# A change to a kernel

A Trainium2 kernel in raw Bass. Each change is traced through the code before it is run; then its result is given, and at the end why.

## The inputs

The reference program's inputs, by name, type and shape:

~~~text
x: float32 [2, 256, 512]
ctx_4096: float32 [2, 512, 512]
L0_attn_norm_w: float32 [512]
L0_attn_in_proj_w: float32 [18560, 512]
L0_attn_conv_w: float32 [10240, 4]
L0_attn_conv_b: float32 [10240]
L0_attn_dt_bias: float32 [128]
L0_attn_A_log: float32 [128]
L0_attn_Dp: float32 [128]
L0_attn_gnorm_w: float32 [8192]
L0_attn_out_proj_w: float32 [512, 8192]
L0_xattn_Wq: float32 [512, 512]
L0_xattn_Wk: float32 [512, 128]
L0_xattn_Wv: float32 [512, 128]
L0_xattn_Wo: float32 [512, 512]
L0_ffn_gate_w: float32 [513, 3]
L0_ffn_gate_b: float32 [3]
L0_ffn_w1: float32 [3, 512, 512]
L0_ffn_b1: float32 [3, 512]
L0_ffn_w2: float32 [3, 512, 512]
L0_ffn_b2: float32 [3, 512]
~~~

## The kernel

This version passes the check below. Parts that the changes do not touch are left out, as marked.

~~~python
from contextlib import ExitStack
import concourse.bass as bass
from concourse import mybir
ALU = mybir.AluOpType
ACT = mybir.ActivationFunctionType
AX = mybir.AxisListType
F32 = mybir.dt.float32
BF16 = mybir.dt.bfloat16
F32R = mybir.dt.float32r
P = 128
NB, SEQ, D = 2, 256, 512
T = NB * SEQ
TT = T // P
KD = D // P
HEADS, HD, GROUPS, NST = 128, 64, 8, 128
DIN = HEADS * HD
TILES = DIN // P
U = TILES // GROUPS
HG = HEADS // GROUPS
KC = 4
GCH = DIN // GROUPS
EPS = 1e-5
EB = SEQ
CS = 512
CT = NB * CS
AH, KVH, AD = 32, 8, 16
REP = AH // KVH
KVW = KVH * AD
SCALE = AD ** -0.5
NE = 3
VIS = int(SEQ * 0.3)
SEL_B = 35
WR = 4
def decoder_program(nc, A):
    with ExitStack() as ctx:
        x_acc = ctx.enter_context(nc.sbuf_tensor("x_acc", [P, TT, D], F32))
        ssm_block(nc, A, x_acc)
        attention_ffn_block(nc, A, x_acc)
def ssm_block(nc, A, x_acc):
    acs_pos = nc.dram_tensor("acs_pos", [3, HEADS, T], BF16).ap()
    acs_neg = nc.dram_tensor("acs_neg", [3, HEADS, T], BF16).ap()
    exp_acs = nc.dram_tensor("exp_acs", [HEADS, NB, P], F32).ap()
    with ExitStack() as ctx:
        def sb(name, shape, dt=F32):
            return ctx.enter_context(nc.sbuf_tensor(name, shape, dt))
        def sem(name):
            return ctx.enter_context(nc.semaphore(name))
        def bank(name):
            return ctx.enter_context(nc.psum_tensor(name, [P, 512], F32))
# ... lines 50 to 94 left out
        minus_half = sb("minus_half", [P, 8])
        ss = sb("ss", [P, TT])
        rs = sb("rs", [P, TT])
        lead = sb("lead", [P, 8])
# ... lines 99 to 112 left out
        rest = m_mat[:, 13, :]
# ... lines 114 to 140 left out
        def p_hid(u):
            return 3 + 2 * u
        def p_gate(u):
            return 4 + 2 * u
        CONSTS = 10
        @block.sync
        def _(sp):
            sp.dma_start(x_tok[:], A["x"]).then_inc(s_x, 16)
            for dst, src in ((ident, "ident"), (causal, "causal"), (norm_w, "norm_w"), (dt_bias, "dt_bias"),
                             (a_log, "a_log")):
                sp.dma_start(dst[:], A[src]).then_inc(s_const, 16)
            sp.dma_start(w_dt, A["w_dt"]).then_inc(s_wdt, 16)
            def load_w(g, u):
                sp.dma_start(w_ring[:, u % WR], A["w_main"][bass.ds(g * U + u, 1)].rearrange(
                    "a p j k o -> (a p) j k o")).then_inc(w_loaded[u % WR], 16)
            def load_bc(g):
                sp.dma_start(w_bc[:], A["w_bc"][bass.ds(g, 1)].rearrange(
                    "a p j k o -> (a p) j k o")).then_inc(wbc_loaded, 16)
            def load_dif(g):
                for r in range(4):
                    for dst, src, row in ((dif_l, acs_neg, 3), (dif_r, acs_pos, 0)):
                        sp.dma_start(dst[32 * r + row:32 * r + row + 3],
                                     src[:, bass.ds(g * HG + r, HG // 4, 4), :]).then_inc(dif_loaded, 16)
            def load_e(g):
                for half in range(2):
                    src = exp_acs[bass.ds(g * HG + half, U, 2)]
                    sp.dma_start(e_bc[half * HD:(half + 1) * HD],
                                 src.unsqueeze(0).to_broadcast([HD, U, NB, P])).then_inc(e_loaded, 16)
            def load_wo(g):
                sp.dma_start(w_out[:], A["w_out"][bass.ds(g, 1)].rearrange(
                    "a p u o -> (a p) u o")).then_inc(wo_loaded, 16)
            load_bc(0)
            for u in range(WR):
                load_w(0, u)
            for dst, src in ((conv_w, "conv_w"), (conv_b, "conv_b"), (d_skip, "d_skip"), (gnorm, "gnorm")):
                sp.dma_start(dst[:], A[src]).then_inc(s_chan, 16)
            load_wo(0)
            sp.wait_ge(vec_step, V["parts"])
            sp.dma_start(acs_pos.rearrange("k h t -> h k t"), parts[:]).then_inc(scratch_out, 16)
            sp.dma_start(acs_neg.rearrange("k h t -> h k t"), nparts[:]).then_inc(scratch_out, 16)
            sp.wait_ge(act_step, S["eT"])
            sp.dma_start(exp_acs.rearrange("h b t -> h (b t)"), eT).then_inc(scratch_out, 16)
            sp.wait_ge(scratch_out, 48)
            sp.wait_ge(pool_step, 3)
            load_dif(0)
            load_e(0)
            with sp.Fori(0, GROUPS - 1) as g:
                sp.wait_ge(proj_ready, PG * g + PCc)
                load_bc(g + 1)
                sp.wait_ge(dif_ready, HG * g + HG)
                load_dif(g + 1)
                for u in range(WR, U):
                    sp.wait_ge(proj_ready, PG * g + p_gate(u - WR))
                    load_w(g, u)
                for u in range(WR):
                    sp.wait_ge(proj_ready, PG * g + p_gate(u + WR))
                    load_w(g + 1, u)
                sp.wait_ge(comb_done, U * g + U + 1)
                load_e(g + 1)
                sp.wait_ge(out_ready, TT * g + TT)
                load_wo(g + 1)
            g = GROUPS - 1
            for u in range(WR, U):
                sp.wait_ge(proj_ready, PG * g + p_gate(u - WR))
                load_w(g, u)
            sp.wait_ge(vec_step, V["ln"])
        @block.gpsimd
        def _(pool):
            nc.gpsimd.memset(dif_l[:], 1.0).then_inc(pool_step, 1)
            nc.gpsimd.memset(dif_r[:], 1.0).then_inc(pool_step, 1)
            nc.gpsimd.memset(minus_half[:], -0.5).then_inc(pool_step, 1)
            pool.wait_ge(pool_step, 3)
            pool.wait_ge(vec_step, V["ms"])
            nc.gpsimd.tensor_tensor(rs[:], ss[:], minus_half[:, 0:TT], ALU.pow).then_inc(pool_step, 1)
            nc.gpsimd.memset(lead[:, 5:6], 0.0).then_inc(gated, 1)
            with pool.Fori(0, GROUPS) as g:
                def decay(u):
                    pool.wait_ge(hc_done, (U + 1) * g + 2 + u)
                    for hh in range(2):
                        ins = nc.gpsimd.tensor_tensor(
                            hcd[:, u % 2, :, hh * HD:(hh + 1) * HD], hc[:, u % 2, 0:TT:2, hh * HD:(hh + 1) * HD],
                            dec_tok[:, :, bass.ds(g * HG + 2 * u + hh, 1)].to_broadcast([P, NB, HD]), ALU.mult)
                    ins.then_inc(hcd_done, 1)
                def mix(u):
                    if u % 2 == 0:
                        pool.wait_ge(exp_done, HG // 4 * g + u // 2 + 1)
                    for h in (2 * u, 2 * u + 1):
                        nc.gpsimd.tensor_tensor(m_mat[:, h, :], m_mat[:, h, :], cb[:], ALU.mult).then_inc(m_done, 1)
                def gated_y(u):
                    pool.wait_ge(comb_done, U * g + u + 1 + 1)
                    late = y_tmp[:, u % 2, :].rearrange("p (b c t) -> p b c t", b=NB, c=2)[:, :, 1, :]
                    nc.gpsimd.tensor_tensor(late, late, off_tmp[:, u % 2], ALU.add).then_inc(yg_done, 1)
                    pool.wait_ge(gate_done, U * g + u + 1 + 1)
                    pool.wait_ge(yg_done, U * g + u + 1)
                    nc.gpsimd.tensor_tensor(yg[:, u, :], y_tmp[:, u % 2, :], gate[:, u % 2, :],
                                            ALU.mult).then_inc(gated, 1)
                    pool.wait_ge(gated, U * g + u + 1 + 1)
                    if u == 0:
                        nc.gpsimd.tensor_tensor(sq_sum[:], yg[:, u, :], yg[:, u, :], ALU.mult).then_inc(sq_done, 2)
                    else:
                        pool.wait_ge(sq_done, 2 * U * g + 2 * u)
                        nc.gpsimd.tensor_tensor(sq[:], yg[:, u, :], yg[:, u, :], ALU.mult).then_inc(sq_done, 1)
                        pool.wait_ge(sq_done, 2 * U * g + 2 * u + 1)
                        nc.gpsimd.tensor_tensor(sq_sum[:], sq_sum[:], sq[:], ALU.add).then_inc(sq_done, 1)
                pool.wait_ge(cb_done, g + 1)
                mix(0)
                decay(0)
                for u in range(1, U):
                    mix(u)
                    decay(u)
                    gated_y(u - 1)
                gated_y(U - 1)
                pool.wait_ge(ms_done, g + 1 + 1)
                nc.gpsimd.tensor_tensor(rstd_g[:], mean_sq[:], minus_half[:, 0:TT], ALU.pow).then_inc(rstd_ready, 1)
            pool.wait_ge(vec_step, V["var"])
            nc.gpsimd.tensor_tensor(rs[:], ss[:], minus_half[:, 0:TT], ALU.pow).then_inc(pool_step, 1)
        @block.scalar
        def _(act):
# ... lines 259 to 278 left out
            for k, s in enumerate((hid_ready, gate_done)):
                nc.scalar.copy(lead[:, 3 + k:4 + k], ones[:, 0:1]).then_inc(s, 1)
            with act.Fori(0, GROUPS) as g:
                def tap(n, wait, slot, col, ps):
                    act.wait_ge(proj_ready, PG * g + wait)
                    if n == 0:
                        act.wait_ge(vec_step, V["start"])
                    act.wait_ge(hid_ready, (U + 2) * g + max(n - 1, 0) + 1)
                    nc.scalar.activation(conv_acc[:, slot, :], ps[:], ACT.Identity, bias=conv_b[:, col],
                                         scale=conv_w[:, col, KC - 1]).then_inc(tap_done, 1)
                def exps(j):
                    act.wait_ge(clamped, HG * g + 4 * j + 4)
                    nc.scalar.activation(m_mat[:, 4 * j:4 * j + 4, :], m_mat[:, 4 * j:4 * j + 4, :], ACT.Exp
                                         ).then_inc(exp_done, 1)
                def silu(n, dst, slot):
                    act.wait_ge(conv_done, (U + 2) * g + n + 1 + 1)
                    nc.scalar.activation(dst, conv_acc[:, slot, :], ACT.Silu).then_inc(hid_ready, 1)
                def silu_gate(u):
                    act.wait_ge(proj_ready, PG * g + p_gate(u))
                    if u < 2:
                        act.wait_ge(gated, U * g + 1)
                    else:
                        act.wait_ge(gated, U * g + u - 1 + 1)
                    nc.scalar.activation(gate[:, u % 2, :], proj_ps[1][:], ACT.Silu).then_inc(gate_done, 1)
                def state_copy(u):
                    act.wait_ge(st_ready, U * g + u + 1)
                    nc.scalar.copy(state[:, u % 2], st_ps[:, 0:NB * P].rearrange("p (b t) -> p b t", b=NB)
                                   ).then_inc(st_copied, 1)
                def scale_wo(u):
                    if u == 0:
                        act.wait_ge(wo_loaded, 16 * g + 16)
                    nc.scalar.activation(w_out[:, u, :], w_out[:, u, :], ACT.Copy,
                                         scale=gnorm[:, bass.ds(g * U + u, 1)]).then_inc(wo_scaled, 1)
                def hid_tile(u):
                    if u < 2:
                        act.wait_ge(comb_done, U * g + 1)
                    else:
                        act.wait_ge(comb_done, U * g + u - 1 + 1)
                    silu(2 + u, hid[:, u % 2, :], u % 2)
# ... lines 318 to 337 left out
        def _(dve):
            n = [0]
            def step(ins, name=None):
                n[0] += 1
                ins.then_inc(vec_step, 1)
                if name:
                    assert V[name] == n[0], (name, n[0])
                dve.wait_ge(vec_step, n[0])
# ... lines 346 to 387 left out
            for k, s in enumerate((conv_done, comb_done, ms_done)):
                nc.vector.memset(lead[:, k:k + 1], 0.0).then_inc(s, 1)
            dve.wait_ge(s_chan, 4 * 16)
            with dve.Fori(0, GROUPS) as g:
# ... lines 392 to 404 left out
                def to_tokens(u):
                    dve.wait_ge(tr_ready, (U + 1) * g + 2 + u)
                    nc.vector.tensor_tensor(
                        hc[:, u % 2].rearrange("p c (h d) -> p c h d", h=2),
                        tr_ps[:].rearrange("p (c h d) -> p c h d", c=TT, h=2),
                        dt_tok[:, :, bass.ds(g * HG + 2 * u, 2)].unsqueeze(3).to_broadcast([P, TT, 2, HD]),
                        ALU.mult).then_inc(hc_done, 1)
                def clamp(h0, h1):
                    for h in range(h0, h1):
                        dve.wait_ge(dif_ready, HG * g + h + 1)
                        nc.vector.tensor_scalar(m_mat[:, h, :], dif_ps[h % 2][:], 0.0, None, ALU.min
                                                ).then_inc(clamped, 1)
# ... lines 417 to 469 left out
        def _(pe):
# ... lines 471 to 493 left out
            with pe.Fori(0, GROUPS) as g:
                def project(ps, w, ks, last):
                    for k in ks:
                        ins = nc.tensor.matmul(ps[:], w[:, k, :], hT[:, k, :], start=k == 0, stop=k == KD - 1)
                    if last:
                        ins.then_inc(proj_ready, 1)
                def hid_proj(u, ks=range(KD)):
                    if 0 in ks:
                        pe.wait_ge(w_loaded[u % WR], 16 * (2 * g + u // WR + 1))
                        pe.wait_ge(conv_done, (U + 2) * g + (u + 2 if u else 1) + 1)
                    project(proj_ps[0], w_ring[:, u % WR, 0], ks, KD - 1 in ks)
                def gate_proj(u, ks=range(KD)):
                    if 0 in ks:
                        if u == 0:
                            pe.wait_ge(conv_done, (U + 2) * g + 2 + 1)
                        else:
                            pe.wait_ge(gate_done, U * g + u + 1)
                    project(proj_ps[1], w_ring[:, u % WR, 1], ks, KD - 1 in ks)
# ... lines 512 to 521 left out
                def transposes(u):
                    pe.wait_ge(hid_ready, (U + 2) * g + 3 + u + 1)
                    pe.wait_ge(hc_done, (U + 1) * g + 1 + u)
                    for c in range(TT):
                        cols = slice(c * P, (c + 1) * P)
                        ins = nc.tensor.transpose(tr_ps[:, cols], hid[:, u % 2, cols], ident[:])
                    ins.then_inc(tr_ready, 1)
# ... lines 529 to 538 left out
                def outputs(u):
# ... lines 540 to 558 left out
                    ins.then_inc(off_ready, 1)
                def out_proj(t, ks):
                    for k in ks:
                        ins = nc.tensor.matmul(out_ps[t][:], yg[:, k, t * P:(t + 1) * P], w_out[:, k, :],
                                               start=k == 0, stop=k == U - 1)
                    if U - 1 in ks:
                        ins.then_inc(out_ready, 1)
# ... lines 566 to 592 left out
                for c in range(TT):
                    cols = slice(c * P, (c + 1) * P)
                    ins = nc.tensor.matmul(y_ps[:, cols], bT[:, cols], cT[:, cols], start=True, stop=True)
                ins.then_inc(cb_ready, 1)
                for u in range(1, U):
# ... lines 598 to 615 left out
                for t in range(TT):
                    ins = nc.tensor.matmul(off_ps[:, t:t + 1], sq_sum[:, t * P:(t + 1) * P], ones[:, 0:1],
                                           start=True, stop=True)
                ins.then_inc(ss_ready, 1)
                out_proj(0, (7,))
# ... lines 621 to 624 left out
                out_proj(3, range(U))
def attention_ffn_block(nc, A, x_acc):
    k_hi_d = nc.dram_tensor("k_hi_d", [P, CT], F32R).ap()
    k_lo_d = nc.dram_tensor("k_lo_d", [P, CT], F32R).ap()
    q_hi_d = nc.dram_tensor("q_hi_d", [KD, P, T], F32R).ap()
    q_lo_d = nc.dram_tensor("q_lo_d", [KD, P, T], F32R).ap()
    with ExitStack() as ctx:
        def sb(name, shape, dt=F32):
            return ctx.enter_context(nc.sbuf_tensor(name, shape, dt))
        def sem(name):
            return ctx.enter_context(nc.semaphore(name))
        max_ps = ctx.enter_context(nc.psum_tensor("max_ps", [P, 2, 512], F32))
        sc_ps = [ctx.enter_context(nc.psum_tensor(f"sc_ps{i}", [P, 2, 512], F32)) for i in range(2)]
        pv_ps = ctx.enter_context(nc.psum_tensor("pv_ps", [P, 512], F32))
        odd_ps = ctx.enter_context(nc.psum_tensor("odd_ps", [P, 512], F32))
        banks = [max_ps[:, 0, :], max_ps[:, 1, :], sc_ps[0][:, 0, :], sc_ps[0][:, 1, :],
                 sc_ps[1][:, 0, :], sc_ps[1][:, 1, :], pv_ps[:], odd_ps[:]]
        ident = sb("ident2", [P, P])
        ctxT = sb("ctxT", [P, KD, CT])
        wk = sb("wk", [P, KD, KVW])
        wv = sb("wv", [P, KD, KVW])
# ... lines 646 to 657 left out
        first = sb("first", [P, P])
        k_hi = sb("k_hi", [P, CT], F32R)
        k_lo = sb("k_lo", [P, CT], F32R)
        v_tok = sb("v_tok", [P, CT // P, KVH, 2 * AD])
        x1T = sb("x1T", [P, KD, T])
        q_hi = sb("q_hi", [P, KD, T], F32R)
        q_lo = sb("q_lo", [P, KD, T], F32R)
        k_st = [sb(f"k_st{i}", [P, CT], F32R) for i in range(2)]
        q_st = [sb(f"q_st{i}", [P, REP // 2, T], F32R) for i in range(2)]
        nmax = sb("nmax", [P, 2, TT, REP])
        m_hi = sb("m_hi", [REP, 2, T], F32R)
        m_lo = sb("m_lo", [REP, 2, T], F32R)
        probs = sb("probs", [P, 2, 2 * 512])
        rden = sb("rden", [P, TT, REP])
        v_kv = [sb(f"v_kv{i}", [P, CT // P, 2 * AD]) for i in range(2)]
        pv = sb("pv", [P, T])
        attn = sb("attn", [P, TT, D])
        attnT = x1T
        x2T = attn
        actT = [ctxT[:, :, 0:T], ctxT[:, :, T:2 * T]]
        bn6 = sb("bn6b", [P, TT, 6])
        mv = sb("mvb", [P, TT, 2])
        var = sb("varb", [P, TT])
        rs = sb("rsb", [P, TT])
        minus_half = sb("minus_halfb", [P, 8])
        lead = sb("leadb", [P, 8])
        asum = sb("asum", [P, TT])
        strength = sb("strength", [P, NB, 2])
# ... lines 686 to 693 left out
        v2 = sb("v2", [P, TT])
        coef = sb("coef", [P, TT, NE])
        coef2 = sb("coef2", [P, TT, NE])
        sel_b = sb("sel_b", [P, NB, 2, NE])
        ctx_in = sem("ctx_in"); wkv_in = sem("wkv_in"); const_in = sem("const_in"); wq_in = sem("wq_in")
        wo_in = sem("wo_in"); w1_in = sem("w1_in"); w2_in = sem("w2_in"); small_in = sem("small_in")
        k_out = sem("k_out"); q_out = sem("q_out"); out_done = sem("out_done2")
        k_done = sem("k_done"); v_done = sem("v_done"); xT_ready = sem("xT_ready"); xT_done = sem("xT_done")
        q_ready = sem("q_ready"); q_hi_done = sem("q_hi_done"); q_lo_done = sem("q_lo_done")
        k_ready = sem("k_ready"); v_ready = sem("v_ready"); k_hi_done = sem("k_hi_done")
        ones_set = sem("ones_set"); halves_set = sem("halves_set")
        st_in = [sem(f"st_in{i}") for i in range(2)]
        row_in = [sem(f"row_in{i}") for i in range(2)]
        smax_ready = sem("smax_ready"); smax_done = sem("smax_done"); mT_ready = sem("mT_ready")
        m_hi_done = sem("m_hi_done"); m_lo_done = sem("m_lo_done")
        sc_ready = sem("sc_ready"); probs_done = sem("probs_done"); pv_ready = sem("pv_ready")
        pv_done = sem("pv_done"); v_slot = sem("v_slot"); pvT_ready = sem("pvT_ready")
        rden_done = sem("rden_done"); attn_done = sem("attn_done")
        aT_ready = sem("aT_ready"); aT_done = sem("aT_done"); o_ready = sem("o_ready")
        ln_step = sem("ln_step"); pow_done = sem("pow_done"); x2_done = sem("x2_done")
# ... lines 714 to 719 left out
        HALF = KVH // 2
        @block.sync
        def _(sp):
            sp.dma_start(ident[:], A["ident"]).then_inc(const_in, 16)
            sp.dma_start(wk[:], A["wk"]).then_inc(wkv_in, 16)
            sp.dma_start(ctxT[:], A["ctxT"]).then_inc(ctx_in, 16)
            sp.dma_start(wv[:], A["wv"]).then_inc(wkv_in, 16)
            sp.dma_start(wq[:], A["wq"]).then_inc(wq_in, 16)
            sp.wait_ge(k_hi_done, NB)
            sp.wait_ge(k_done, NB)
            sp.dma_start(k_hi_d.bitcast(F32), k_hi[:].bitcast(F32)).then_inc(k_out, 16)
            sp.dma_start(k_lo_d.bitcast(F32), k_lo[:].bitcast(F32)).then_inc(k_out, 16)
            sp.wait_ge(q_hi_done, KD)
            sp.wait_ge(q_lo_done, KD)
            sp.dma_start(q_hi_d.rearrange("j p t -> p j t").bitcast(F32), q_hi[:].bitcast(F32)).then_inc(q_out, 16)
            sp.dma_start(q_lo_d.rearrange("j p t -> p j t").bitcast(F32), q_lo[:].bitcast(F32)).then_inc(q_out, 16)
            sp.wait_ge(k_out, 32)
            sp.wait_ge(q_out, 32)
            sp.wait_ge(ones_set, 2)
            k_hi_v, k_lo_v = (k.bitcast(F32).rearrange("(i s d) t -> s i d t", s=2, d=AD) for k in (k_hi_d, k_lo_d))
            q_hi_v, q_lo_v = (q.bitcast(F32).rearrange("j (s m par d) t -> s par j d m t", s=2, par=2, d=AD)
                              for q in (q_hi_d, q_lo_d))
            def load_stacks(i, s):
                for par in range(2):
                    for j, (qs, ks) in enumerate(((q_hi_v, k_hi_v), (q_hi_v, k_lo_v), (q_lo_v, k_hi_v))):
                        r = 64 * par + AD * j
                        sp.dma_start(k_st[s][r:r + AD, :].bitcast(F32),
                                     ks[s, bass.ds(i, 1)].rearrange("a d t -> (a d) t")).then_inc(st_in[s], 16)
                        sp.dma_start(q_st[s][r:r + AD].bitcast(F32),
                                     qs[s, par, bass.ds(i, 1)].rearrange("a d m t -> (a d) m t")
                                     ).then_inc(st_in[s], 16)
            def load_rows(kv, s):
                sp.wait_ge(m_lo_done, kv + 1 + 1)
                for h in range(REP):
                    for row, src in ((3 * AD, m_hi), (3 * AD + 1, m_lo)):
                        r = 64 * (h % 2) + row
                        sp.dma_start(q_st[s][r:r + 1, h // 2, :].bitcast(F32),
                                     src[h:h + 1, s, :].bitcast(F32)).then_inc(row_in[s], 16)
            load_stacks(0, 0)
            load_stacks(0, 1)
            sp.dma_start(wo[:], A["wo"]).then_inc(wo_in, 16)
            for name, dst in (("vision", vision), ("text", text), ("first", first), ("every", every),
                              ("b1", b1), ("gate_w", gate_w)):
                sp.dma_start(dst[:], A[name]).then_inc(small_in, 16)
            sp.dma_start(gate_r[:], A["gate_r"].partition_broadcast(P)).then_inc(small_in, 16)
            sp.dma_start(gate_b[:], A["gate_b"].partition_broadcast(P)).then_inc(small_in, 16)
            sp.dma_start(b2[:], A["b2"].partition_broadcast(P)).then_inc(small_in, 16)
            sp.dma_start(w1[:], A["w1"]).then_inc(w1_in, 16)
            sp.dma_start(w2[:], A["w2"]).then_inc(w2_in, 16)
            load_rows(0, 0)
            with sp.Fori(0, HALF - 1) as i:
                load_rows(2 * i + 1, 1)
                sp.wait_ge(pv_ready, 2 * i + 1)
                load_stacks(i + 1, 0)
                load_rows(2 * i + 2, 0)
                sp.wait_ge(pv_ready, 2 * i + 2)
                load_stacks(i + 1, 1)
            load_rows(KVH - 1, 1)
            sp.wait_ge(ln_done, TT)
            sp.dma_start(A["out"], x_acc[:]).then_inc(out_done, 16)
            sp.wait_ge(out_done, 16)
        @block.gpsimd
        def _(pool):
            nc.gpsimd.memset(minus_half[:], -0.5).then_inc(halves_set, 1)
            pool.wait_ge(halves_set, 1)
            pool.wait_ge(v_done, 3)
            def fill_v(kv, s):
                nc.gpsimd.tensor_copy(v_kv[s][:], v_tok[:, :, bass.ds(kv, 1), :].rearrange("p c a d -> p c (a d)")
                                      ).then_inc(v_slot, 1)
            fill_v(0, 0)
            fill_v(1, 1)
            with pool.Fori(0, HALF - 1) as i:
                pool.wait_ge(pv_ready, 2 * i + 1)
                fill_v(2 * i + 2, 0)
                pool.wait_ge(pv_ready, 2 * i + 2)
                fill_v(2 * i + 3, 1)
            for n in range(2):
                pool.wait_ge(ln_step, 9 * n + 9)
                nc.gpsimd.tensor_tensor(rs[:], var[:], minus_half[:, 0:TT], ALU.pow).then_inc(pow_done, 1)
        @block.scalar
        def _(act):
            act.wait_ge(halves_set, 1)
            for b in range(NB):
                act.wait_ge(k_ready, b + 1)
                nc.scalar.copy(k_hi[:, b * CS:(b + 1) * CS], banks[b]).then_inc(k_hi_done, 1)
            for j in range(KD):
                act.wait_ge(q_ready, j + 1)
                nc.scalar.mul(q_hi[:, j, :], banks[j], SCALE).then_inc(q_hi_done, 1)
            def max_row(kv, s):
                act.wait_ge(mT_ready, kv + 1)
                nc.scalar.copy(m_hi[:, s, :], odd_ps[0:REP, :]).then_inc(m_hi_done, 1)
            def exps(kv, n):
                act.wait_ge(sc_ready, 8 * kv + n + 1)
                nc.scalar.activation(probs[:, n % 2, :], sc_ps[n % 2][:].rearrange("p a k -> p (a k)"), ACT.Exp
                                     ).then_inc(probs_done, 1)
            nc.scalar.copy(lead[:, 4:5], minus_half[:, 0:1]).then_inc(probs_done, 2)
            max_row(0, 0)
            def head(kv, s, more):
                for n in range(8):
                    exps(kv, n)
                act.wait_ge(pv_ready, kv + 1)
                nc.scalar.copy(pv[:], pv_ps[:]).then_inc(pv_done, 1)
                if more:
                    max_row(kv + 1, 1 - s)
            with act.Fori(0, HALF - 1) as i:
                head(2 * i, 0, True)
                head(2 * i + 1, 1, True)
            head(KVH - 2, 0, True)
            head(KVH - 1, 1, False)
            act.wait_ge(soft_in, 1)
            nc.scalar.activation(pe_[:], lg[:], ACT.Exp).then_inc(soft_out, 1)
            act.wait_ge(small_in, 9 * 16)
            for e, func in enumerate((ACT.Tanh, ACT.Gelu, ACT.Silu)):
                for f in range(KD):
                    act.wait_ge(pre_ready, KD * e + f + 1)
                    nc.scalar.activation(actT[e % 2][:, f, :], banks[f], func, bias=b1[:, e, f:f + 1]
                                         ).then_inc(act_done, 1)
        @block.vector
        def _(dve):
            nc.vector.memset(k_st[0][:].bitcast(F32), 1.0).then_inc(ones_set, 1)
            nc.vector.memset(k_st[1][:].bitcast(F32), 1.0).then_inc(ones_set, 1)
            nc.vector.memset(v_tok[:, :, :, AD:2 * AD], 1.0).then_inc(v_done, 1)
            for k, s in enumerate((attn_done, smax_done, m_lo_done)):
                nc.vector.memset(lead[:, k:k + 1], 0.0).then_inc(s, 1)
            for b in range(NB):
                dve.wait_ge(k_hi_done, b + 1)
                cols = slice(b * CS, (b + 1) * CS)
                nc.vector.tensor_tensor(k_lo[:, cols], banks[b], k_hi[:, cols].bitcast(F32), ALU.subtract
                                        ).then_inc(k_done, 1)
            for h in range(2):
                dve.wait_ge(v_ready, h + 1)
                nc.vector.tensor_copy(v_tok[:, 4 * h:4 * h + 4, :, 0:AD],
                                      banks[2 + h].rearrange("p (c k d) -> p c k d", c=4, k=KVH)).then_inc(v_done, 1)
            for k in range(KD):
                dve.wait_ge(xT_ready, k + 1)
                nc.vector.tensor_copy(x1T[:, k, :], banks[4 + k]).then_inc(xT_done, 1)
            for j in range(KD):
                dve.wait_ge(q_hi_done, j + 1)
                nc.vector.scalar_tensor_tensor(q_lo[:, j, :], banks[j], SCALE, q_hi[:, j, :].bitcast(F32),
                                               ALU.mult, ALU.subtract).then_inc(q_lo_done, 1)
            def row_max(kv, s, n):
                dve.wait_ge(smax_ready, 8 * kv + n + 1)
                t, m = n // 2, n % 2
                nc.vector.tensor_reduce(nmax[:, s, t, 2 * m:2 * m + 2], max_ps[:], AX.X, ALU.max, negate=True
                                        ).then_inc(smax_done, 1)
            def max_row(kv, s):
                dve.wait_ge(m_hi_done, kv + 1)
                nc.vector.tensor_tensor(m_lo[:, s, :], odd_ps[0:REP, :], m_hi[:, s, :].bitcast(F32), ALU.subtract
                                        ).then_inc(m_lo_done, 1)
            def normalise(kv):
                dve.wait_ge(pvT_ready, kv + 1)
                out = odd_ps[:].rearrange("p (t h d) -> p t h d", t=TT, h=REP)
                nc.vector.reciprocal(rden[:], out[:, :, :, AD]).then_inc(rden_done, 1)
                dve.wait_ge(rden_done, kv + 1)
                nc.vector.tensor_tensor(
                    attn[:, :, bass.ds(kv * REP * AD, REP * AD)].rearrange("p t (h d) -> p t h d", h=REP),
                    out[:, :, :, 0:AD], rden[:].unsqueeze(3).to_broadcast([P, TT, REP, AD]),
                    ALU.mult).then_inc(attn_done, 1)
            for n in range(8):
                row_max(0, 0, n)
            max_row(0, 0)
            def head(kv, s):
                for n in range(8):
                    row_max(kv + 1, 1 - s, n)
                    if n == 3 and not (isinstance(kv, int) and kv == 0):
                        normalise(kv - 1)
                max_row(kv + 1, 1 - s)
            head(0, 0)
            with dve.Fori(0, HALF - 1) as i:
                head(2 * i + 1, 1)
                head(2 * i + 2, 0)
            normalise(KVH - 2)
            normalise(KVH - 1)
            for k in range(KD):
                dve.wait_ge(aT_ready, k + 1)
                nc.vector.tensor_copy(attnT[:, k, :], banks[k]).then_inc(aT_done, 1)
            def layernorm(n, done):
                at = 9 * n
                for t in range(TT):
# ... lines 899 to 902 left out
                dve.wait_ge(ln_step, at + 2 * TT)
                nc.vector.tensor_scalar(var[:], mv[:, :, 1], EPS, None, ALU.add).then_inc(ln_step, 1)
                dve.wait_ge(pow_done, n + 1)
                for t in range(TT):
# ... lines 907 to 909 left out
            def link(ins):
                c[0] += 1
                ins.then_inc(chain, 1)
                dve.wait_ge(chain, c[0])
# ... lines 914 to 917 left out
            dve.wait_ge(x2_done, TT)
            nc.vector.tensor_reduce(asum[:], x_acc[:], AX.X, ALU.add, apply_absolute_value=True).then_inc(asum_done, 1)
            for k in range(KD):
                dve.wait_ge(x2T_ready, k + 1)
# ... lines 922 to 925 left out
            link(nc.vector.tensor_scalar(strength[:, :, 0], sums[:, :, 0], 1.0 / (VIS * D), 1e-8, ALU.mult, ALU.add))
            link(nc.vector.tensor_scalar(strength[:, :, 1], sums[:, :, 1], 1.0 / ((SEQ - VIS) * D), None, ALU.mult))
            link(nc.vector.reciprocal(ratio[:], strength[:, :, 0]))
            link(nc.vector.tensor_tensor(ratio[:], ratio[:], strength[:, :, 1], ALU.mult))
# ... lines 930 to 976 left out
        def _(pe):
# ... lines 978 to 991 left out
            def turn(src, ready, first_bank):
                for k in range(KD):
                    for t in range(TT):
                        ins = nc.tensor.transpose(banks[first_bank + k][:, t * P:(t + 1) * P],
                                                  src[:, t, k * P:(k + 1) * P], ident[:])
                    ins.then_inc(ready, 1)
# ... lines 998 to 1007 left out
                                           start=k == 0, stop=k == KD - 1)
                ins.then_inc(q_ready, 1)
            pe.wait_ge(q_lo_done, KD)
            def row_scores(kv, s, n, visit):
                t, m = n // 2, n % 2
                if n == 0:
                    pe.wait_ge(st_in[s], 16 * 12 * visit)
                pe.wait_ge(smax_done, 8 * kv + n + 1)
                for par in range(2):
                    rows = slice(64 * par, 64 * par + 3 * AD)
                    ins = nc.tensor.matmul(max_ps[:, par, :], q_st[s][rows, m, t * P:(t + 1) * P],
                                           k_st[s][rows, (t // 2) * CS:(t // 2 + 1) * CS], start=True, stop=True)
                ins.then_inc(smax_ready, 1)
            def max_rows(kv, s):
                pe.wait_ge(smax_done, 8 * kv + 8 + 1)
                pe.wait_ge(m_lo_done, kv + 1)
                if not (isinstance(kv, int) and kv < 2):
                    pe.wait_ge(attn_done, kv - 1 + 1)
                for t in range(TT):
                    ins = nc.tensor.transpose(odd_ps[0:REP, t * P:(t + 1) * P], nmax[:, s, t, :], ident[:])
                ins.then_inc(mT_ready, 1)
            def scores(kv, s, n, visit):
                b, c = divmod(n, CS // P)
                if n == 0:
                    pe.wait_ge(row_in[s], 16 * 8 * visit)
                pe.wait_ge(probs_done, 8 * kv + n - 1 + 2)
                for m in range(REP // 2):
                    for par in range(2):
                        rows = slice(64 * par, 64 * par + 3 * AD + 2)
                        ins = nc.tensor.matmul(sc_ps[n % 2][:, par, m * SEQ:(m + 1) * SEQ],
                                               k_st[s][rows, b * CS + c * P:b * CS + (c + 1) * P],
                                               q_st[s][rows, m, b * SEQ:(b + 1) * SEQ], start=True, stop=True)
                ins.then_inc(sc_ready, 1)
            def values(kv, s, n):
                b, c = divmod(n, CS // P)
                pe.wait_ge(probs_done, 8 * kv + n + 1 + 2)
                if n == 0:
                    pe.wait_ge(v_slot, kv + 1)
                    if not (isinstance(kv, int) and kv == 0):
                        pe.wait_ge(pv_done, kv)
                for h in range(REP):
                    at = (2 * (h % 2) + h // 2) * SEQ
                    ins = nc.tensor.matmul(pv_ps[32 * h:32 * h + 2 * AD, b * SEQ:(b + 1) * SEQ],
                                           v_kv[s][:, b * (CS // P) + c, :], probs[:, n % 2, at:at + SEQ],
                                           start=c == 0, stop=c == CS // P - 1)
                if n == 7:
                    ins.then_inc(pv_ready, 1)
            def turn_pv(kv):
                pe.wait_ge(pv_done, kv + 1)
                for t in range(TT):
                    ins = nc.tensor.transpose(odd_ps[:, t * P:(t + 1) * P], pv[:, t * P:(t + 1) * P], ident[:])
                ins.then_inc(pvT_ready, 1)
            for n in range(8):
                row_scores(0, 0, n, 1)
            max_rows(0, 0)
            def head(kv, s, visit, more=True):
                for n in range(8):
                    if n == 0:
                        scores(kv, s, 0, visit)
                    if more:
                        row_scores(kv + 1, 1 - s, n, visit + s)
                    if n == 1 and not (isinstance(kv, int) and kv == 0):
                        pe.wait_ge(m_lo_done, kv + 2)
                        turn_pv(kv - 1)
                    if n < 7:
                        scores(kv, s, n + 1, visit)
                    values(kv, s, n)
                if more:
                    max_rows(kv + 1, 1 - s)
            head(0, 0, 1)
            with pe.Fori(0, HALF - 1) as i:
                head(2 * i + 1, 1, i + 1)
                head(2 * i + 2, 0, i + 2)
            head(KVH - 1, 1, HALF, False)
            pe.wait_ge(attn_done, KVH - 1 + 1)
            turn_pv(KVH - 1)
            pe.wait_ge(attn_done, KVH + 1)
            turn(attn, aT_ready, 0)
            pe.wait_ge(wo_in, 16)
            pe.wait_ge(aT_done, KD)
            for t in range(TT):
                for k in range(KD):
# ... lines 1090 to 1095 left out
            for b in range(NB):
                for i, parts in enumerate(((vision,), (text, every))):
                    for j, mask in enumerate(parts):
                        at = 2 * b + i
                        ins = nc.tensor.matmul(odd_ps[:, at:at + 1], mask[:], asum[:, 2 * b + j:2 * b + j + 1],
# ... lines 1101 to 1111 left out
            def up(e):
                for f in range(KD):
                    if e:
                        pe.wait_ge(act_done, KD * (e - 1) + f + 1)
                    for k in range(KD):
                        ins = nc.tensor.matmul(banks[f], w1[:, e, k, f * P:(f + 1) * P], x2T[:, k, :],
                                               start=k == 0, stop=k == KD - 1)
                    ins.then_inc(pre_ready, 1)
# ... lines 1120 to 1143 left out
V = {"ms": 2, "xn": 6, "hT0": 8, "hT1": 9, "hT2": 10, "hT3": 11, "u": 12, "dtT": 26, "acs": 32, "parts": 38,
     "start": 40, "var": 49, "ln": 53}
S = {"eT": 10}
E = {"dt": 5, "dt_tr": 6, "dec_tr": 7}
def kernel(**inputs):
# ... lines 1149 to 1152 left out
    def columns(vec, n):
        return np.ascontiguousarray(vec.reshape(n, P).T)
    def weight_tiles(rows):
        n = rows.shape[0] // P
        return rows.reshape(n, P, KD, P).transpose(0, 3, 2, 1)
# ... lines 1158 to 1177 left out
    def rows_k(m):
        return m.reshape(-1, P, m.shape[-1]).transpose(1, 0, 2)
# ... lines 1180 to 1196 left out
    for name, a in parts.items():
        arrays["in_" + name] = np.ascontiguousarray(a)
        aps[name] = nc.dram_tensor("in_" + name, a.shape, F32, kind="ExternalInput").ap()
    aps["out"] = nc.dram_tensor("out_dram", [P, TT, D], F32, kind="ExternalOutput").ap()
# ... lines 1201 to 1205 left out
~~~

## The check

Each version is built for the chip and then run in the instruction-level simulator with its race detector on. The run must end, and the outputs must be finite and agree with the reference within bounds. A version can fail by a data race, a semaphore race, a deadlock, NaN or inf, wrong values, a read of memory that it has not written, or a refusal by the build. The simulator fills memory that was never written with NaN and refuses most reads of bytes that still belong to an earlier tile.

## Change 1, to the kernel above

~~~diff
--- before.py
+++ after.py
@@ -30,6 +30,7 @@
 NE = 3
 VIS = int(SEQ * 0.3)
 SEL_B = 35
+RING = 3
 WR = 4
 def decoder_program(nc, A):
     with ExitStack() as ctx:
@@ -628,6 +629,8 @@
     k_lo_d = nc.dram_tensor("k_lo_d", [P, CT], F32R).ap()
     q_hi_d = nc.dram_tensor("q_hi_d", [KD, P, T], F32R).ap()
     q_lo_d = nc.dram_tensor("q_lo_d", [KD, P, T], F32R).ap()
+    k_stack = nc.dram_tensor("k_stack", [KVH, 3 * AD, CT], F32R).ap().bitcast(F32)
+    q_stack = nc.dram_tensor("q_stack", [2, KVH * REP // 2, 3 * AD, T], F32R).ap().bitcast(F32)
     with ExitStack() as ctx:
         def sb(name, shape, dt=F32):
             return ctx.enter_context(nc.sbuf_tensor(name, shape, dt))
@@ -662,14 +665,14 @@
         x1T = sb("x1T", [P, KD, T])
         q_hi = sb("q_hi", [P, KD, T], F32R)
         q_lo = sb("q_lo", [P, KD, T], F32R)
-        k_st = [sb(f"k_st{i}", [P, CT], F32R) for i in range(2)]
-        q_st = [sb(f"q_st{i}", [P, REP // 2, T], F32R) for i in range(2)]
-        nmax = sb("nmax", [P, 2, TT, REP])
-        m_hi = sb("m_hi", [REP, 2, T], F32R)
-        m_lo = sb("m_lo", [REP, 2, T], F32R)
+        k_st = [sb(f"k_st{i}", [P, CT], F32R) for i in range(RING)]
+        q_st = [sb(f"q_st{i}", [P, REP // 2, T], F32R) for i in range(RING)]
+        nmax = sb("nmax", [P, RING, TT, REP])
+        m_hi = sb("m_hi", [REP, RING, T], F32R)
+        m_lo = sb("m_lo", [REP, RING, T], F32R)
         probs = sb("probs", [P, 2, 2 * 512])
         rden = sb("rden", [P, TT, REP])
-        v_kv = [sb(f"v_kv{i}", [P, CT // P, 2 * AD]) for i in range(2)]
+        v_kv = [sb(f"v_kv{i}", [P, CT // P, 2 * AD]) for i in range(RING)]
         pv = sb("pv", [P, T])
         attn = sb("attn", [P, TT, D])
         attnT = x1T
@@ -697,13 +700,13 @@
         sel_b = sb("sel_b", [P, NB, 2, NE])
         ctx_in = sem("ctx_in"); wkv_in = sem("wkv_in"); const_in = sem("const_in"); wq_in = sem("wq_in")
         wo_in = sem("wo_in"); w1_in = sem("w1_in"); w2_in = sem("w2_in"); small_in = sem("small_in")
-        k_out = sem("k_out"); q_out = sem("q_out"); out_done = sem("out_done2")
+        k_out = sem("k_out"); stacked = sem("stacked"); q_out = sem("q_out"); out_done = sem("out_done2")
         k_done = sem("k_done"); v_done = sem("v_done"); xT_ready = sem("xT_ready"); xT_done = sem("xT_done")
         q_ready = sem("q_ready"); q_hi_done = sem("q_hi_done"); q_lo_done = sem("q_lo_done")
         k_ready = sem("k_ready"); v_ready = sem("v_ready"); k_hi_done = sem("k_hi_done")
         ones_set = sem("ones_set"); halves_set = sem("halves_set")
-        st_in = [sem(f"st_in{i}") for i in range(2)]
-        row_in = [sem(f"row_in{i}") for i in range(2)]
+        st_in = [sem(f"st_in{i}") for i in range(RING)]
+        row_in = [sem(f"row_in{i}") for i in range(RING)]
         smax_ready = sem("smax_ready"); smax_done = sem("smax_done"); mT_ready = sem("mT_ready")
         m_hi_done = sem("m_hi_done"); m_lo_done = sem("m_lo_done")
         sc_ready = sem("sc_ready"); probs_done = sem("probs_done"); pv_ready = sem("pv_ready")
@@ -734,29 +737,34 @@
             sp.dma_start(q_hi_d.rearrange("j p t -> p j t").bitcast(F32), q_hi[:].bitcast(F32)).then_inc(q_out, 16)
             sp.dma_start(q_lo_d.rearrange("j p t -> p j t").bitcast(F32), q_lo[:].bitcast(F32)).then_inc(q_out, 16)
             sp.wait_ge(k_out, 32)
+            for j, ks in enumerate((k_hi_d, k_lo_d, k_hi_d)):
+                sp.dma_start(k_stack[:, AD * j:AD * (j + 1), :],
+                             ks.bitcast(F32).rearrange("(k d) t -> k d t", d=AD)).then_inc(stacked, 16)
             sp.wait_ge(q_out, 32)
-            sp.wait_ge(ones_set, 2)
-            k_hi_v, k_lo_v = (k.bitcast(F32).rearrange("(i s d) t -> s i d t", s=2, d=AD) for k in (k_hi_d, k_lo_d))
-            q_hi_v, q_lo_v = (q.bitcast(F32).rearrange("j (s m par d) t -> s par j d m t", s=2, par=2, d=AD)
-                              for q in (q_hi_d, q_lo_d))
-            def load_stacks(i, s):
+            for j, qs in enumerate((q_hi_d, q_hi_d, q_lo_d)):
+                rows = qs.bitcast(F32).rearrange("j p t -> (j p) t").rearrange(
+                    "(m par d) t -> par m d t", par=2, d=AD)
                 for par in range(2):
-                    for j, (qs, ks) in enumerate(((q_hi_v, k_hi_v), (q_hi_v, k_lo_v), (q_lo_v, k_hi_v))):
-                        r = 64 * par + AD * j
-                        sp.dma_start(k_st[s][r:r + AD, :].bitcast(F32),
-                                     ks[s, bass.ds(i, 1)].rearrange("a d t -> (a d) t")).then_inc(st_in[s], 16)
-                        sp.dma_start(q_st[s][r:r + AD].bitcast(F32),
-                                     qs[s, par, bass.ds(i, 1)].rearrange("a d m t -> (a d) m t")
-                                     ).then_inc(st_in[s], 16)
-            def load_rows(kv, s):
+                    sp.dma_start(q_stack[par, :, AD * j:AD * (j + 1)], rows[par]).then_inc(stacked, 16)
+            sp.wait_ge(stacked, 9 * 16)
+            sp.wait_ge(ones_set, RING)
+            def load_stacks(kv):
+                for par in range(2):
+                    rows = slice(64 * par, 64 * par + 3 * AD)
+                    sp.dma_start(k_st[kv % RING][rows].bitcast(F32), k_stack[kv]).then_inc(st_in[kv % RING], 16)
+                    sp.dma_start(q_st[kv % RING][rows].bitcast(F32),
+                                 q_stack[par, kv * REP // 2:(kv + 1) * REP // 2].rearrange("m r t -> r m t")
+                                 ).then_inc(st_in[kv % RING], 16)
+            def load_rows(kv):
+                s = kv % RING
                 sp.wait_ge(m_lo_done, kv + 1 + 1)
                 for h in range(REP):
                     for row, src in ((3 * AD, m_hi), (3 * AD + 1, m_lo)):
                         r = 64 * (h % 2) + row
                         sp.dma_start(q_st[s][r:r + 1, h // 2, :].bitcast(F32),
                                      src[h:h + 1, s, :].bitcast(F32)).then_inc(row_in[s], 16)
-            load_stacks(0, 0)
-            load_stacks(0, 1)
+            for kv in range(RING):
+                load_stacks(kv)
             sp.dma_start(wo[:], A["wo"]).then_inc(wo_in, 16)
             for name, dst in (("vision", vision), ("text", text), ("first", first), ("every", every),
                               ("b1", b1), ("gate_w", gate_w)):
@@ -766,15 +774,12 @@
             sp.dma_start(b2[:], A["b2"].partition_broadcast(P)).then_inc(small_in, 16)
             sp.dma_start(w1[:], A["w1"]).then_inc(w1_in, 16)
             sp.dma_start(w2[:], A["w2"]).then_inc(w2_in, 16)
-            load_rows(0, 0)
-            with sp.Fori(0, HALF - 1) as i:
-                load_rows(2 * i + 1, 1)
-                sp.wait_ge(pv_ready, 2 * i + 1)
-                load_stacks(i + 1, 0)
-                load_rows(2 * i + 2, 0)
-                sp.wait_ge(pv_ready, 2 * i + 2)
-                load_stacks(i + 1, 1)
-            load_rows(KVH - 1, 1)
+            load_rows(0)
+            for kv in range(1, KVH):
+                load_rows(kv)
+                if kv + 2 < KVH:
+                    sp.wait_ge(sc_ready, 8 * kv)
+                    load_stacks(kv + 2)
             sp.wait_ge(ln_done, TT)
             sp.dma_start(A["out"], x_acc[:]).then_inc(out_done, 16)
             sp.wait_ge(out_done, 16)
@@ -786,13 +791,11 @@
             def fill_v(kv, s):
                 nc.gpsimd.tensor_copy(v_kv[s][:], v_tok[:, :, bass.ds(kv, 1), :].rearrange("p c a d -> p c (a d)")
                                       ).then_inc(v_slot, 1)
-            fill_v(0, 0)
-            fill_v(1, 1)
-            with pool.Fori(0, HALF - 1) as i:
-                pool.wait_ge(pv_ready, 2 * i + 1)
-                fill_v(2 * i + 2, 0)
-                pool.wait_ge(pv_ready, 2 * i + 2)
-                fill_v(2 * i + 3, 1)
+            for kv in range(RING):
+                fill_v(kv, kv)
+            for kv in range(RING, KVH):
+                pool.wait_ge(pv_ready, kv - RING + 1)
+                fill_v(kv, kv % RING)
             for n in range(2):
                 pool.wait_ge(ln_step, 9 * n + 9)
                 nc.gpsimd.tensor_tensor(rs[:], var[:], minus_half[:, 0:TT], ALU.pow).then_inc(pow_done, 1)
@@ -813,18 +816,19 @@
                 nc.scalar.activation(probs[:, n % 2, :], sc_ps[n % 2][:].rearrange("p a k -> p (a k)"), ACT.Exp
                                      ).then_inc(probs_done, 1)
             nc.scalar.copy(lead[:, 4:5], minus_half[:, 0:1]).then_inc(probs_done, 2)
+            nc.scalar.copy(lead[:, 5:6], minus_half[:, 0:1]).then_inc(pv_done, 1)
             max_row(0, 0)
-            def head(kv, s, more):
+            def head(kv, s, more=True):
                 for n in range(8):
                     exps(kv, n)
+                    if n == 4 and more:
+                        max_row(kv + 1, (s + 1) % RING)
                 act.wait_ge(pv_ready, kv + 1)
                 nc.scalar.copy(pv[:], pv_ps[:]).then_inc(pv_done, 1)
-                if more:
-                    max_row(kv + 1, 1 - s)
-            with act.Fori(0, HALF - 1) as i:
-                head(2 * i, 0, True)
-                head(2 * i + 1, 1, True)
-            head(KVH - 2, 0, True)
+            with act.Fori(0, 2) as i:
+                for s in range(RING):
+                    head(RING * i + s, s)
+            head(KVH - 2, 0)
             head(KVH - 1, 1, False)
             act.wait_ge(soft_in, 1)
             nc.scalar.activation(pe_[:], lg[:], ACT.Exp).then_inc(soft_out, 1)
@@ -836,8 +840,8 @@
                                          ).then_inc(act_done, 1)
         @block.vector
         def _(dve):
-            nc.vector.memset(k_st[0][:].bitcast(F32), 1.0).then_inc(ones_set, 1)
-            nc.vector.memset(k_st[1][:].bitcast(F32), 1.0).then_inc(ones_set, 1)
+            for s in range(RING):
+                nc.vector.memset(k_st[s][:].bitcast(F32), 1.0).then_inc(ones_set, 1)
             nc.vector.memset(v_tok[:, :, :, AD:2 * AD], 1.0).then_inc(v_done, 1)
             for k, s in enumerate((attn_done, smax_done, m_lo_done)):
                 nc.vector.memset(lead[:, k:k + 1], 0.0).then_inc(s, 1)
@@ -875,21 +879,28 @@
                     attn[:, :, bass.ds(kv * REP * AD, REP * AD)].rearrange("p t (h d) -> p t h d", h=REP),
                     out[:, :, :, 0:AD], rden[:].unsqueeze(3).to_broadcast([P, TT, REP, AD]),
                     ALU.mult).then_inc(attn_done, 1)
+            def head(kv, s, rest, ahead):
+                if rest:
+                    for n in range(5, 8):
+                        row_max(kv + 1, (s + 1) % RING, n)
+                if ahead:
+                    row_max(kv + 2, (s + 2) % RING, 0)
+                if rest:
+                    max_row(kv + 1, (s + 1) % RING)
+                if ahead:
+                    for n in range(1, 5):
+                        row_max(kv + 2, (s + 2) % RING, n)
+                normalise(kv)
             for n in range(8):
                 row_max(0, 0, n)
             max_row(0, 0)
-            def head(kv, s):
-                for n in range(8):
-                    row_max(kv + 1, 1 - s, n)
-                    if n == 3 and not (isinstance(kv, int) and kv == 0):
-                        normalise(kv - 1)
-                max_row(kv + 1, 1 - s)
-            head(0, 0)
-            with dve.Fori(0, HALF - 1) as i:
-                head(2 * i + 1, 1)
-                head(2 * i + 2, 0)
-            normalise(KVH - 2)
-            normalise(KVH - 1)
+            for n in range(5):
+                row_max(1, 1, n)
+            with dve.Fori(0, 2) as i:
+                for s in range(RING):
+                    head(RING * i + s, s, True, True)
+            head(KVH - 2, 0, True, False)
+            head(KVH - 1, 1, False, False)
             for k in range(KD):
                 dve.wait_ge(aT_ready, k + 1)
                 nc.vector.tensor_copy(attnT[:, k, :], banks[k]).then_inc(aT_done, 1)
@@ -1011,7 +1022,7 @@
             def row_scores(kv, s, n, visit):
                 t, m = n // 2, n % 2
                 if n == 0:
-                    pe.wait_ge(st_in[s], 16 * 12 * visit)
+                    pe.wait_ge(st_in[s], 16 * 4 * visit)
                 pe.wait_ge(smax_done, 8 * kv + n + 1)
                 for par in range(2):
                     rows = slice(64 * par, 64 * par + 3 * AD)
@@ -1021,7 +1032,7 @@
             def max_rows(kv, s):
                 pe.wait_ge(smax_done, 8 * kv + 8 + 1)
                 pe.wait_ge(m_lo_done, kv + 1)
-                if not (isinstance(kv, int) and kv < 2):
+                if not (isinstance(kv, int) and kv < 1):
                     pe.wait_ge(attn_done, kv - 1 + 1)
                 for t in range(TT):
                     ins = nc.tensor.transpose(odd_ps[0:REP, t * P:(t + 1) * P], nmax[:, s, t, :], ident[:])
@@ -1043,8 +1054,7 @@
                 pe.wait_ge(probs_done, 8 * kv + n + 1 + 2)
                 if n == 0:
                     pe.wait_ge(v_slot, kv + 1)
-                    if not (isinstance(kv, int) and kv == 0):
-                        pe.wait_ge(pv_done, kv)
+                    pe.wait_ge(pv_done, kv + 1)
                 for h in range(REP):
                     at = (2 * (h % 2) + h // 2) * SEQ
                     ins = nc.tensor.matmul(pv_ps[32 * h:32 * h + 2 * AD, b * SEQ:(b + 1) * SEQ],
@@ -1053,34 +1063,36 @@
                 if n == 7:
                     ins.then_inc(pv_ready, 1)
             def turn_pv(kv):
-                pe.wait_ge(pv_done, kv + 1)
+                pe.wait_ge(pv_done, kv + 1 + 1)
+                pe.wait_ge(m_lo_done, min(kv + 2, KVH) + 1 if isinstance(kv, int) else kv + 3)
+                pe.wait_ge(attn_done, kv + 1)
                 for t in range(TT):
                     ins = nc.tensor.transpose(odd_ps[:, t * P:(t + 1) * P], pv[:, t * P:(t + 1) * P], ident[:])
                 ins.then_inc(pvT_ready, 1)
             for n in range(8):
                 row_scores(0, 0, n, 1)
             max_rows(0, 0)
-            def head(kv, s, visit, more=True):
+            for n in range(5):
+                row_scores(1, 1, n, 1)
+            def head(kv, s, visit, rest=True, ahead=True):
+                s1, s2 = (s + 1) % RING, (s + 2) % RING
+                scores(kv, s, 0, visit)
                 for n in range(8):
-                    if n == 0:
-                        scores(kv, s, 0, visit)
-                    if more:
-                        row_scores(kv + 1, 1 - s, n, visit + s)
-                    if n == 1 and not (isinstance(kv, int) and kv == 0):
-                        pe.wait_ge(m_lo_done, kv + 2)
-                        turn_pv(kv - 1)
+                    if rest and n == 4:
+                        max_rows(kv + 1, s1)
+                    if rest and n < 3:
+                        row_scores(kv + 1, s1, n + 5, None)
+                    if ahead and n >= 3:
+                        row_scores(kv + 2, s2, n - 3, visit + (s > 0))
                     if n < 7:
                         scores(kv, s, n + 1, visit)
                     values(kv, s, n)
-                if more:
-                    max_rows(kv + 1, 1 - s)
-            head(0, 0, 1)
-            with pe.Fori(0, HALF - 1) as i:
-                head(2 * i + 1, 1, i + 1)
-                head(2 * i + 2, 0, i + 2)
-            head(KVH - 1, 1, HALF, False)
-            pe.wait_ge(attn_done, KVH - 1 + 1)
-            turn_pv(KVH - 1)
+                turn_pv(kv)
+            with pe.Fori(0, 2) as i:
+                for s in range(RING):
+                    head(RING * i + s, s, i + 1)
+            head(KVH - 2, 0, 3, True, False)
+            head(KVH - 1, 1, 3, False, False)
             pe.wait_ge(attn_done, KVH + 1)
             turn(attn, aT_ready, 0)
             pe.wait_ge(wo_in, 16)
~~~

### Trace

1. The hunks, in order.
- Constants: `RING = 3`.
- DRAM: `k_stack` [8, 48, 1024], `q_stack` [2, 16, 48, 512].
- SBUF: `k_st`, `q_st`, `nmax`, `m_hi`, `m_lo`, `v_kv` go from two slots to three.
- Semaphores: `stacked` is new; `st_in` and `row_in` become three each.
- SP: nine DRAM-to-DRAM copies build the stacks; four loads per head instead of twelve; an unrolled head loop whose reload waits on `sc_ready`.
- Pool: `fill_v` on three slots, unrolled.
- ACT: a lead increment of `pv_done`; `max_row` moves to n == 4; `Fori(0, 2)` over three slots.
- DVE: three `ones_set` memsets; a new `head` order with `normalise(kv)` at its end.
- PE: `st_in` threshold 64 per visit; changed waits in `max_rows`, `values`, `turn_pv`; row scores run five chunks further ahead.

2. DRAM layout. `k_hi_d` is [128, 1024]; "(k d) t" with d=16 gives [8, 16, 1024], the shape of `k_stack[:, 16j:16j+16, :]`. `q_hi_d` [4, 128, 512] merges to [512, 512]; "(m par d)" gives m=16, so `rows[par]` is [16, 16, 512], as is the destination. The old order was j, s, m, par, d with kv = 2j+s, so the flat m index is 2kv+m. The load takes `kv * REP // 2:(kv + 1) * REP // 2`, e.g. kv=5 gives 10:12. The j order is (hi, hi, lo) for q and (hi, lo, hi) for k, the same pairs as before. The values agree.

3. Are the stacks read before they land? `k_out` 32 precedes the k copies, `q_out` 32 the q copies, and `sp.wait_ge(stacked, 9 * 16)` covers 3 + 6 copies in full. The Trainium skill's DMA page says only the full increment shows landed data, and the full sum is what is awaited. The nine destinations are disjoint. `ones_set` 3 orders the three `k_st` memsets before the loads; rows 48 and 49 of each half keep 1.0.

4. Slot reload on SP. `load_stacks(kv + 2)` lands in slot (kv-1)%3. Its last readers are `scores(kv-1, 7)`, which raises `sc_ready` to 8kv, and the earlier row scores. For kv=1: head 3 into slot 0 after 8. For kv=5: head 7 into slot 1 after 40, once head 4 is scored. The loads write rows 0-47 and 64-111. Rows 48, 49, 112, 113 of `q_st` are rewritten by `load_rows(kv+3)` after `m_lo_done` kv+5, which lies behind a transpose the PE issues after `scores(kv, 7)`. PE matmuls complete in program order, so this is ordered.

5. Thresholds. `st_in[s]` gets 4 × 16 per load and is awaited at `16 * 4 * visit`. `visit + (s > 0)`: s=0 reads slot 2 on the same visit; s=1 reads slot 0 on the next; s=2 reads slot 1 on the next. Head 5 (i=1, s=2) asks slot 1 for visit 3, which is head 7: loads 1, 4, 7. `row_in` gets 128 per head; heads 6 and 7 use visit 3. The `None` visit only meets n=5..7, so the `n == 0` branch never uses it. Could increments for a later visit meet an earlier wait? Each reload is issued after `sc_ready` of the slot's previous head, whose wait has already passed.

6. Single `max_ps` and the orders. PE: row scores 0:0-7, `max_rows(0)`, 1:0-4; head 0 gives 1:5,6,7, 2:0, `max_rows(1)`, 2:1-4. DVE: 0:0-7, `max_row(0)`, 1:0-4; head 0 gives 1:5-7, 2:0, `max_row(1)`, 2:1-4, `normalise(0)`. They match. `row_scores(2, 1)` needs `smax_done` 18 = lead 1 + 17 reductions, i.e. 2:0 reduced, which DVE does before `max_row(1)`.

7. Does ACT's n == 4 position cause a cycle? ACT runs exps 0-4 of head kv, then waits for `mT_ready` kv+2. On PE `scores(kv, 4)` is issued at n=3, and `values(kv, 3)` needs only exp 3. `max_rows(kv+1)` then needs `smax_done` 8kv+17, `m_lo_done` kv+2 and `attn_done` kv+1; all stem from work before ACT's block. `scores(kv, 5)` wants `probs_done` 8kv+6 = 2 + exps 0-3 of this head. `values(kv, 4)` wants exp 4, already issued. No cycle arises.

8. `odd_ps`. It is shared by `max_rows` and `turn_pv`. `max_rows(kv+1)` waits `attn_done` kv+1 = lead + normalises 0..kv-1. `turn_pv(kv)` waits `m_lo_done` kv+3 = lead + max rows 0..kv+1, so both the ACT and DVE reads are finished. For kv=6 and 7 the `min` gives 9 = 1 + 8, reachable. ACT reads first and DVE waits `m_hi_done`, so the two never meet in the bank. `max_rows(1)` waits `attn_done` 1, met by the lead; nothing has been turned yet.

9. `pv_ps` and `pv`. With the new lead, `values(kv, 0)` waits `pv_done` kv+1, i.e. copies 0..kv-1. `turn_pv(kv)` waits kv+2, i.e. its own copy. ACT overwrites `pv` for kv+1 after `pv_ready` kv+2, behind `turn_pv(kv)` on the in-order PE. The lead writes `lead[:, 5:6]`, a column apart from 0-2 and 4, from `minus_half`, which ACT has awaited.

10. End of head. PE waits at `turn_pv(kv)` for ACT's copy; DVE waits in `normalise(kv)` for `pvT_ready` kv+1. Before it DVE has reduced kv+2:0-4, all of whose scores precede `turn_pv(kv)`. SP at kv+1 needs `m_lo_done` kv+3, given at n=4 of head kv, then `sc_ready` 8kv+8, given by n=6. Head 3's stacks are thus issued before head 1's n=3 needs them. Last trip: head 6 finishes 7:5-7, head 7 only normalises, and `attn_done` ends at 9 = `KVH + 1`.

11. Small buffers across three slots. `m_hi` slot s is rewritten for kv+3 after `mT_ready` kv+4; the earlier `load_rows(kv)` DMA was awaited by PE at `scores(kv, 0)`. `nmax` slot reuse is behind the older transpose through `m_hi_done`. `fill_v(3, 0)` waits `pv_ready` 1, and `values` waits `v_slot` kv+1; heads 6 and 7 fill slots 0 and 1 after `pv_ready` 4 and 5.

12. Space. Growth is 4096 + 4096 + 64 + 2048 + 2048 + 1024 = 13,376 bytes. Printed tiles plus `x_acc` come to about 107,700 bytes. The omitted lines are not printed, so the total cannot be formed. The names used imply roughly 93 KiB more, about 198 KiB against the 208 KiB usable on the Trainium skill's SBUF page. That leaves some risk, not a finding. Three further semaphores are small against the 256 on the core, of which some are reserved.

13. Weighing. The riskiest new access is the reload of slot (kv-1)%3 one head early; `sp.wait_ge(sc_ready, 8 * kv)` closes it. The shared `odd_ps` is closed by the two waits added to `turn_pv`. No fault is found in the printed lines; the unseen space total is the main remainder. The forecast is a pass.

Verdict before the run: it passes the check (chance of passing: 87 in 100).

### Result

The version passed the check.

## Why change 1 passed

A near version failed with a data race:

~~~text
PsumBankConflict: PSUM bank conflict (core 0): PE WRITE(odd_ps) and the earlier DVE READ(odd_ps) both use PSUM bank 7, partitions 0-31, and nothing orders them: the earlier instruction is DVE instruction #778 and engine PE is only synchronized with DVE instructions through #776.
Prior Instruction I-2830 : DVE TensorTensor wait:S[rden_done]>=7 out=[dt.float32@attn_set+384:[[2048, 128], [512, 4], [1, 64]]] in=[dt.float32@odd_ps_set:[[512, 128], [32, 16], [1, 16]], dt.float32@rden_set:[[16, 128], [1, 16], [0, 16]]] op=AluOpType.mult  update:S[attn_done]++1
[cut]
~~~

From that version to this one:

~~~diff
--- before.py
+++ after.py
@@ -1066,4 +1066,5 @@
                 pe.wait_ge(pv_done, kv + 1 + 1)
                 pe.wait_ge(m_lo_done, min(kv + 2, KVH) + 1 if isinstance(kv, int) else kv + 3)
+                pe.wait_ge(attn_done, kv + 1)
                 for t in range(TT):
                     ins = nc.tensor.transpose(odd_ps[:, t * P:(t + 1) * P], pv[:, t * P:(t + 1) * P], ident[:])
~~~

`odd_ps` holds both the turned maxima and the turned `pv`. The place most easily broken is `turn_pv(KVH - 1)`. It overwrites the bank that `normalise(6)` reads, and `pe.wait_ge(attn_done, kv + 1)` keeps it right: at kv = 7 it asks for 8, the lead plus the eight-minus-one calls 0 to 6.

For kv = 1 to 6 the PE has already awaited the previous normalise, because `max_rows(kv + 1)` asks `attn_done` kv + 1. Head 7 has `rest=False`, so no such call runs. The other wait asks `min(kv + 2, KVH) + 1` = 9, met by `max_row(7)`, which DVE issues before `normalise(6)`.

The near version lacks exactly that wait. Its message names DVE #778, writing `attn_set+384` after `rden_done` 7: 384 = 6 × 64, so `normalise(6)`. The PE write is likely `turn_pv(7)`, and #776 is likely the subtraction in `max_row(7)`, two instructions earlier.

The old kernel had `pe.wait_ge(attn_done, KVH - 1 + 1)` before `turn_pv(KVH - 1)`; this change moves that protection inside `turn_pv`. The message supplies the checker's rule: a PE write and a DVE read of one bank and partitions must be ordered. The Trainium skill's PSUM page gives the chip's rule by bank and quadrant.

The trace in hindsight. The forecast was right. Step 8 decided it in part: it found the sharing of `odd_ps`, and step 13 credits the two waits in `turn_pv`. Step 8 discusses only the `max_row` reads for `turn_pv`; it never tests `turn_pv(7)` against `normalise(6)`, where `m_lo_done` 9 gives no cover.

Step 12 is false: "Printed tiles plus `x_acc` come to about 107,700 bytes". They come to about 129,700 bytes with three slots. Its "roughly 93 KiB more" is a guess on left-out lines, so "about 198 KiB" rests on nothing firm. The pass settles that the build finds room.

The counts in steps 4 to 7 and 9 to 11 recompute correctly.

To carry over. When a PSUM bank serves two uses and the head loop's last trip drops one use, check that the dropped call's waits are still made for the remaining writer. Count the threshold for the last head against every reader of the bank, since a clamped count such as `min(kv + 2, KVH) + 1` may stop short of the latest read.
